# A change to a kernel

A Trainium2 kernel in raw Bass. Each change is traced through the code before it is run; then its result is given, and at the end why.

## The inputs

The reference program's inputs, by name, type and shape:

~~~text
x: float32 [16, 256, 256]
ctx_1024: float32 [16, 256, 256]
mask_BxSxS2_fk0: float32 [16, 256, 256]
L0_xattn_Wq: float32 [256, 256]
L0_xattn_bq: float32 [256]
L0_xattn_Wk: float32 [256, 256]
L0_xattn_bk: float32 [256]
L0_xattn_Wv: float32 [256, 256]
L0_xattn_bv: float32 [256]
L0_xattn_Wo: float32 [256, 256]
L0_xattn_bo: float32 [256]
L0_xattn_Wg: float32 [256, 256]
L0_xattn_bg: float32 [256]
L0_xattn_W1: float32 [1024, 256]
L0_xattn_b1: float32 [1024]
L0_xattn_W2: float32 [256, 1024]
L0_xattn_b2: float32 [256]
L0_xattn_g1: float32 [256]
L0_xattn_be1: float32 [256]
L0_xattn_g2: float32 [256]
L0_xattn_be2: float32 [256]
L1_xattn_ln1_s: float32 [256]
L1_xattn_ln1_b: float32 [256]
L1_xattn_sa_wq: float32 [256, 256]
L1_xattn_sa_wk: float32 [256, 256]
L1_xattn_sa_wv: float32 [256, 256]
L1_xattn_sa_wo: float32 [256, 256]
L1_xattn_ln2_s: float32 [256]
L1_xattn_ln2_b: float32 [256]
L1_xattn_ca_wq: float32 [256, 256]
L1_xattn_ca_wk: float32 [256, 256]
L1_xattn_ca_wv: float32 [256, 256]
L1_xattn_ca_wo: float32 [256, 256]
L1_xattn_ln3_s: float32 [256]
L1_xattn_ln3_b: float32 [256]
L1_xattn_mlp_w1: float32 [256, 1024]
L1_xattn_mlp_b1: float32 [1024]
L1_xattn_mlp_w2: float32 [1024, 256]
L1_xattn_mlp_b2: float32 [256]
~~~

## The kernel

This version passes the check below. Parts that the changes do not touch are left out, as marked.

~~~python
from contextlib import ExitStack
import concourse.bass as bass
from concourse import mybir
F32 = mybir.dt.float32
F32R = mybir.dt.float32r
BF16 = mybir.dt.bfloat16
ALU = mybir.AluOpType
ACT = mybir.ActivationFunctionType
AX_X = mybir.AxisListType.X
P = 128
B, S, D = 16, 256, 256
H, HD = 16, 16
FF = 1024
KC = D // P
TT = S // P
FT = FF // P
CH = 4
BLK = 32
NPASS = 3
MLP = (0, 2)
KEYED = (1, 2)
ALL = (0, 1, 2)
NTASK = NPASS * B
Q_PARTS = (0, 0, 1, 1, 0, 2)
K_PARTS = (0, 1, 0, 1, 2, 0)
NBLK = len(Q_PARTS)
ROWS = NBLK * HD
NSPLIT = 3
TOP = CH * NSPLIT
VW = HD + 1
HEAD = tuple(8 * (c // 2) + 2 * j + c % 2 for c in range(CH) for j in range(CH))
LN_EPS = (1e-5, 1e-6, 1e-6)
MASKED = 1e9
# ... lines 34 to 40 stand in the diff
LAG = 3
R_LAG, T_LAG, E_LAG = 6, 7, 8
PV_LAG = (8, 12, 12)
# ... lines 44 to 98 stand in the diff
            return es.enter_context(nc.sbuf_tensor(name, shape, dt))
        def sem(name):
            return es.enter_context(nc.semaphore(name))
        def ev(name, per=1, passes=ALL, credit=0):
            return Event(sem(name), per, passes, credit)
        def dev(name, dmas=1, passes=ALL, credit=0):
            return DmaEvent([sem(f"{name}_{i}") for i in range(2)], dmas, passes, credit)
# ... lines 106 to 120 stand in the diff
        ct_hl = sb("ct_hl", [P, 2, KC, S], F32R)
        ct_hi, ct_lo = ct_hl[:, 0], ct_hl[:, 1]
        q_f, k_f = sb("q_f", [P, KC, S]), sb("k_f", [P, KC, S])
        q_part, k_part = sb("q_part", [P, 3, KC, S], BF16), sb("k_part", [P, 3, KC, S], BF16)
        q_stack, k_stack = sb("q_stack", [ROWS + TOP, 2, H, S], BF16), sb("k_stack", [ROWS + TOP, 2, H, S], BF16)
        v_sb = sb("v_sb", [P, 2, TT, H, VW])
        prob = sb("prob", [P, 4, TT, S])
        neg_max = sb("neg_max", [P, 4, TT])
        top = sb("top", [P, 2, TT, CH])
        top_part = sb("top_part", [P, 2, TT, CH, NSPLIT], BF16)
# ... lines 131 to 137 stand in the diff
        rden = sb("rden", [P, CH, S // BLK])
        o_n = sb("o_n", [P, KC, S // BLK, BLK])
        o_f = sb("o_f", [P, KC, S])
# ... lines 141 to 153 stand in the diff
        m_ps = es.enter_context(nc.psum_tensor("m_ps", [P, 512], F32))
        d_ps = es.enter_context(nc.psum_tensor("d_ps", [P, 2, 512], F32))
        x_mid = nc.dram_tensor("x_mid", (2, B, S, D), F32, kind="Internal").ap()
        ct_kept = nc.dram_tensor("ct_kept", (B, P, 2, KC, S), F32, kind="Internal").ap()
        parts = nc.dram_tensor("parts", (2, 2, 3, KC, HD, H // KC, S), BF16, kind="Internal").ap()
        def tokens(dram):
            return dram.rearrange("(t p) d -> p t d", p=P)
        passed = sem("passed")
        const_landed, unit_landed = sem("const_landed"), sem("unit_landed")
        x_landed, res_landed = dev("x_landed"), dev("res_landed")
        ctx_landed, mask_landed = dev("ctx_landed", 1, (0,)), dev("mask_landed", 1, (0,))
        ct_stored, ct_landed = dev("ct_stored", 1, (0,)), dev("ct_landed", 1, (2,))
        q_written, k_written = dev("q_written", KC), dev("k_written", KC)
        stacked, stored = dev("stacked", 2 * NBLK), dev("stored", credit=1)
        xt_mm, ct_mm, x2t_mm = ev("xt_mm"), ev("ct_mm", 1, (0,)), ev("x2t_mm", 1, MLP)
        q_mm, k_mm, v_mm = ev("q_mm"), ev("k_mm"), ev("v_mm")
        s_mm, t_mm, pv_mm = ev("s_mm", H), ev("t_mm", H, (0,)), ev("pv_mm", CH)
        top_mm, st_mm = ev("top_mm", CH, KEYED), ev("st_mm", H, KEYED)
        proj_mm = ev("proj_mm")
        w1_mm, w2_mm = ev("w1_mm", 4, MLP), ev("w2_mm", 1, MLP)
        xt_f, ct_f, x2t_f = ev("xt_f"), ev("ct_f", 1, (0,)), ev("x2t_f", 1, MLP)
        q_done, k_done = ev("q_done"), ev("k_done")
        p_done, pt_even = ev("p_done", H, (0,)), ev("pt_even", H // 2, (0,))
        top_row, e_done = ev("top_row", CH, KEYED), ev("e_done", H, KEYED)
# ... lines 178 to 183 stand in the diff
        ot_h = ev("ot_h")
        q_p2, k_p2 = ev("q_p2"), ev("k_p2")
        v_done, u_done, pt_odd = ev("v_done"), ev("u_done", H), ev("pt_odd", H // 2, (0,))
# ... lines 187 to 189 left out
        x2_done, h_h, y_done = ev("x2_done"), ev("h_h", 4, MLP), ev("y_done", 1, MLP, credit=1)
        ln_rstd, ln2_rstd = ev("ln_rstd"), ev("ln2_rstd", 1, MLP)
        xt_l, ct_l, x2t_l, ot_l = ev("xt_l"), ev("ct_l", 1, (0,)), ev("x2t_l", 1, MLP), ev("ot_l")
        q_r, q_p3, k_r, k_p3 = ev("q_r"), ev("q_p3"), ev("k_r"), ev("k_p3")
# ... lines 194 to 199 stand in the diff
            t, ht = earlier_head(st, h, lag)
            return (t, ht) if has(t, passes) else (None, 0)
        def chunk_at(st, h, back=0):
# ... lines 203 to 207 left out
        def ring_free(eng, st, t, ht):
# ... lines 209 to 243 stand in the diff
                if st.s is not None and (st.s, h) in UNIT_LOAD_AT:
# ... lines 245 to 257 stand in the diff
                if h == 8 and has(st.prev, (0,)):
                    sp.wait_ge(ct_l.sem, ct_l.after(st.prev))
                    sp.sem_inc(passed, 1)
                    sp.dma_start(ct_kept[st.prev.b], ct_hl[:, :, :, :].bitcast(F32)).then_inc(ct_stored.of(st.prev), 16)
                if h == 0 and has(st.nxt, (0,)):
                    if st.prev:
                        sp.wait_ge(u_done.sem, u_done.after(st.prev))
                        sp.sem_inc(passed, 1)
# ... lines 266 to 274 stand in the diff
                    sp.dma_start(x_in[:, st.nxt2.par], tokens(source(st.nxt2))).then_inc(x_landed.of(st.nxt2), 16)
# ... lines 276 to 315 left out
                if h == 12 and has(st.cur, (0,)):
                    if st.prev:
                        sp.wait_ge(ct_mm.sem, ct_mm.after(st.prev))
                        sp.sem_inc(passed, 1)
                    sp.dma_start(c_in[:, :, :], tokens(ctx[st.cur.b])).then_inc(ctx_landed.of(st.cur), 16)
                if h == 15 and has(st.prev, (1,)):
# ... lines 322 to 340 stand in the diff
                for n, (lhs, rhs) in enumerate(terms):
                    last = mm(dst, lhs, rhs, start=(opens and n == 0), stop=(closes and n == len(terms) - 1))
                return last
            def flip(dst, src):
                for k in range(KC):
                    for t in range(TT):
# ... lines 347 to 357 stand in the diff
                if st.nxt:
                    pe.wait_ge(v_done.sem, v_done.after(st.nxt))
                elif has(st.old, MLP):
                    pe.wait_ge(h_done.sem, h_done.after(st.old))
                else:
                    pe.wait_ge(x2_done.sem, x2_done.after(st.old))
            def by_token(bank, sources, opens=True, closes=True):
# ... lines 365 to 372 stand in the diff
                if task.first:
                    pe.wait_ge(unit_hi, units[task.p] + 1)
                    pe.wait_ge(unit_lo, units[task.p] + 1)
            def scores(st, h):
# ... lines 377 to 379 left out
                before, hb = earlier_head(st, h, 2)
# ... lines 381 to 400 left out
            def top_rows(st, t, c):
# ... lines 402 to 407 left out
                for q in range(TT):
                    last = mm(o_ps[ROWS:ROWS + TOP, S + q * P:S + (q + 1) * P],
                              top_part[:, c % 2, q].rearrange("p j n -> p (j n)"), ident_bf[:, :],
                              start=True, stop=True, tile_position=(0, ROWS))
                last.then_inc(top_mm.sem, 1)
# ... lines 413 to 419 stand in the diff
                if has(before, KEYED):
                    pe.wait_ge(e_done.sem, e_done.after(before, hb + 1))
                elif before and h % 2:
                    pe.wait_ge(pt_odd.sem, pt_odd.after(before))
                elif before:
                    pe.wait_ge(pt_even.sem, pt_even.after(before))
                for k in range(TT):
                    lo = P if (t.p == 1 and k) else 0
                    last = mm(t_ps[:, h % 2, k * S:k * S + S - lo],
# ... lines 429 to 435 stand in the diff
                    pe.wait_ge(v_done.sem, v_done.after(t))
                    before = st.prev if t is st.cur else st.old
                else:
                    before = t
# ... lines 440 to 460 left out
            def slot(st, h):
# ... lines 462 to 476 left out
                if h == 2 and has(st.nxt):
                    weights(st.nxt, UNIT_QKV)
                    pe.wait_ge(xt_f.sem, xt_f.after(st.nxt))
                    pe.wait_ge(xt_l.sem, xt_l.after(st.nxt))
                    if st.old:
# ... lines 482 to 488 stand in the diff
                        pe.wait_ge(ct_landed.of(st.nxt), ct_landed.after(st.nxt))
# ... lines 490 to 497 stand in the diff
                        pe.wait_ge(x2t_f.sem, x2t_f.after(st.old))
# ... lines 499 to 501 left out
                if 5 <= h <= 8 and has(st.old, MLP):
# ... lines 503 to 523 left out
                    last.then_inc(w1_mm.sem, 1)
                if h == V_AT and has(st.nxt):
                    if has(st.old, MLP):
# ... lines 527 to 539 stand in the diff
                    pe.wait_ge(ot_l.sem, ot_l.after(t))
# ... lines 541 to 562 stand in the diff
                    if has(st.prev, (0,)):
                        pe.wait_ge(ct_f.sem, ct_f.after(st.prev))
                    elif has(st.old, MLP):
# ... lines 566 to 574 left out
                    values(st, t, c)
# ... lines 576 to 582 stand in the diff
                for b in range(2):
# ... lines 584 to 612 left out
            def slot(st, h):
# ... lines 614 to 619 left out
                if h == 2 and has(st.old, MLP):
                    act.wait_ge(x2t_mm.sem, x2t_mm.after(st.old))
# ... lines 622 to 628 stand in the diff
                    act.wait_ge(q_mm.sem, q_mm.after(st.nxt))
                    if st.cur:
                        act.wait_ge(q_p3.sem, q_p3.after(st.cur))
                        act.wait_ge(q_written.of(st.cur), q_written.after(st.cur))
# ... lines 633 to 657 left out
                if h == 5 and has(st.prev, (0,)):
# ... lines 659 to 665 left out
                    act.sem_inc(passed, 1)
                    nc.scalar.activation(ct_hi[:, :, :], turned, ACT.Copy)
                    nc.scalar.activation(tf_b[:, :, :], turned, ACT.Copy).then_inc(ct_f.sem, 1)
# ... lines 669 to 674 stand in the diff
                    for f in range(2):
                        c = C_B1 + FT * MLP.index(st.old.p) + 2 * n + f
                        last = nc.scalar.activation(h_f[:, n % 2, f, :], d_ps[:, n % 2, f * S:(f + 1) * S], ACT.Relu,
                                                    bias=cols_sb[:, c:c + 1])
# ... lines 679 to 694 left out
        @block.vector
# ... lines 696 to 702 stand in the diff
            v.tensor_copy(ident_bf[:, :], ident_sb[:, :]).then_inc(setup, 1)
            v.tensor_reduce(one_hot[ROWS:ROWS + TOP, :], ident_sb[ROWS:ROWS + TOP, ROWS:ROWS + TOP]
                            .rearrange("p (j n) -> p j n", n=NSPLIT), AX_X, ALU.add).then_inc(setup, 1)
            def score_guard(st, h):
                t = st.cur
                dve.wait_ge(s_mm.sem, s_mm.after(t, h + 1))
                if t.p == 2:
                    v.tensor_reduce(top[:, h // CH % 2, :, h % CH], s_ps[:, h % 2, :].rearrange("p (q k) -> p q k", q=TT),
# ... lines 711 to 728 stand in the diff
                for t in range(TT):
                    last = v.bn_stats(st_t[:, t, :], src[:, t, :])
                last.then_inc(done.sem, 1)
            def aggregate(task, st_t, mv_t, ve_t, eps, stats_done, mv_done, ve_done):
                dve.wait_ge(stats_done.sem, stats_done.after(task))
                dve.sem_inc(passed, 1)
                for t in range(TT):
                    last = v.bn_aggr(mv_t[:, t, :], st_t[:, t, :])
                last.then_inc(mv_done.sem, 1)
                dve.wait_ge(mv_done.sem, mv_done.after(task))
                v.tensor_scalar(ve_t[:, :], mv_t[:, :, 1], eps, None, ALU.add).then_inc(ve_done.sem, 1)
# ... lines 740 to 744 left out
            def slot(st, h):
# ... lines 746 to 789 left out
                if h == 9 and has(st.nxt2):
                    dve.wait_ge(x_landed.of(st.nxt2), x_landed.after(st.nxt2))
                    if st.nxt:
                        dve.wait_ge(ln_mv.sem, ln_mv.after(st.nxt))
                    statistics(x_in[:, st.nxt2.par], stats, ln_stats)
                if h == 10 and has(st.nxt2):
# ... lines 796 to 802 stand in the diff
                        dve.wait_ge(pv_mm.sem, pv_mm.after(st.prev))
                    for k in range(TT):
                        dst = v_sb[:, st.nxt.par, k, :, 0:HD]
                        src = d_ps[:, 1, k * D:(k + 1) * D].rearrange("p (h d) -> p h d", d=HD)
                        if st.nxt.p == 0:
                            bv = rows_sb[:, R_BV, :].rearrange("p (h d) -> p h d", d=HD)
# ... lines 809 to 815 left out
                if has(st.prev) and h == O_AT[st.prev.p] + 1:
                    t = st.prev
                    dve.wait_ge(proj_mm.sem, proj_mm.after(t))
                    if t.p == 0:
# ... lines 820 to 827 stand in the diff
                    t = st.prev
                    dve.wait_ge(x2_done.sem, x2_done.after(t))
                    if st.old:
                        dve.wait_ge(ln2_mv.sem, ln2_mv.after(st.old))
                    statistics(x2[:, t.par], stats2, ln2_stats)
# ... lines 833 to 851 stand in the diff
                if t and ht % 2:
                    dve.wait_ge(t_mm.sem, t_mm.after(t, ht + 1))
                    ring_free(dve, st, t, ht)
                    v.tensor_copy(prob_t[:, ht % 8], t_ps[:, 1, :]).then_inc(pt_odd.sem, 1)
                if st.s is not None:
                    for u in UNIT_AT.get((st.s, h), ()):
                        dve.wait_ge(unit_landed, 16 * (u + 1))
                        unit_users_done(dve, u)
                        _, place, hi, _ = unit_io(u)
                        v.tensor_copy(hi, place).then_inc(unit_hi, 1)
            dve.sem_inc(y_done.sem, 1)
            steps(dve, lambda st: [slot(st, h) for h in range(H)])
# ... lines 864 to 884 stand in the diff
                g.tensor_tensor(dst, a, b, ALU.subtract).then_inc(done, 1)
            def per_token(row):
                return rows_sb[:, row, :].unsqueeze(1).to_broadcast([P, TT, D])
            def top_split(st, t, c):
                pool.wait_ge(u_done.sem, u_done.after(t, CH * (c + 1)))
                before, cb = (t, c - 2) if c >= 2 else (st.prev if t is st.cur else st.old, c + 2)
                if has(before, KEYED):
                    pool.wait_ge(top_mm.sem, top_mm.after(before, cb + 1))
                src, part = top[:, c % 2], top_part[:, c % 2]
# ... lines 894 to 899 left out
                g.tensor_tensor(part[:, :, :, 2], top_rest[:, :, :], part[:, :, :, 1], ALU.subtract)\
                    .then_inc(top_3.sem, 1)
            def slot(st, h):
# ... lines 903 to 908 stand in the diff
                if h == 3 and has(st.old, MLP):
                    pool.wait_ge(x2t_f.sem, x2t_f.after(st.old))
                    sub(x2t_lo[:, :, :], tf_b[:, :, :], x2t_hi[:, :, :], x2t_l.sem)
# ... lines 912 to 935 left out
                if h == 12 and has(st.old, MLP):
                    pool.wait_ge(x2_hat_done.sem, x2_hat_done.after(st.old))
                    r = R_B2 + MLP.index(st.old.p)
                    g.tensor_tensor(x2[:, st.old.par], x2[:, st.old.par], per_token(r), ALU.add)\
                        .then_inc(x2b_done.sem, 1)
                if h == 10 and has(st.nxt2):
# ... lines 942 to 951 stand in the diff
                        _, place, hi, lo = unit_io(u)
                        sub(lo, place, hi, unit_lo)
            steps(pool, lambda st: [slot(st, h) for h in range(H)])
def kernel(**inputs):
# ... lines 956 to 959 left out
    l0 = {k[len("L0_xattn_"):]: v for k, v in a.items() if k.startswith("L0")}
    l1 = {k[len("L1_xattn_"):]: v for k, v in a.items() if k.startswith("L1")}
    none = np.zeros((D, D), np.float32)
    lanes = np.arange(D).reshape(KC, H // KC, HD).transpose(0, 2, 1).reshape(-1)
    wa = np.stack([
# ... lines 965 to 968 left out
    wm1 = np.stack([l0["W1"].T, l1["mlp_w1"]])
    wm2 = np.stack([l0["W2"].T, l1["mlp_w2"]])
# ... lines 971 to 977 stand in the diff
    nc = bacc.Bacc("TRN2", target_bir_lowering=False, num_devices=1)
    args = [nc.dram_tensor(k, v.shape, mybir.dt.from_np(v.dtype), kind="ExternalInput").ap() for k, v in arrays.items()]
    out = nc.dram_tensor("out", (B, S, D), F32, kind="ExternalOutput").ap()
# ... lines 981 to 983 left out
~~~

## The check

Each version is built for the chip and then run in the instruction-level simulator with its race detector on. The run must end, and the outputs must be finite and agree with the reference within bounds. A version can fail by a data race, a semaphore race, a deadlock, NaN or inf, wrong values, a read of memory that it has not written, or a refusal by the build. The simulator fills memory that was never written with NaN and refuses most reads of bytes that still belong to an earlier tile.

## Change 1, to the kernel above

~~~diff
--- before.py
+++ after.py
@@ -34,7 +34,7 @@
 HUGE = 3e38
 WQ, WK, WV, WO, WG = range(5)
 C_LN, C_LN2, C_BQ, C_BK, C_B1, NCOL = 0, 12, 20, 22, 24, 40
-R_BV, R_BO, R_BG, R_B2, NROW = 0, 1, 2, 3, 5
+R_BV, R_BO, R_B2, R_BG, NROW = 0, 1, 2, 4, 5
 UNITS = (("a", 0, (WQ, WK, WV)), ("a", 0, (WO, WG)), ("w1", 0, ()), ("w2", 0, ()),
          ("a", 1, (WQ, WK, WV)), ("a", 1, (WO,)), ("w1", 1, ()), ("w2", 1, ()),
          ("a", 2, (WQ, WK, WV)), ("a", 2, (WO,)))
@@ -44,55 +44,78 @@
 V_AT = 10
 NORM_AT = (6, 10, 10)
 UNIT_AT = {(-2, 14): (0,), (-1, 13): (1,), (0, 3): (2,), (0, 12): (3,),
-           (14, 12): (4,), (16, 13): (5,), (17, 9): (6,), (17, 14): (7,), (30, 12): (8,), (32, 13): (9,)}
-UNIT_LOAD_AT = {(-2, 2): 0, (-1, 0): 1, (-1, 14): 2, (0, 5): 3, (1, 0): 4, (15, 0): 5, (17, 1): 6, (17, 11): 7,
-                (18 - 1, 15): 8, (31, 0): 9}
+           (1, 5): (4,), (17, 2): (5,), (17, 10): (6,), (17, 15): (7,), (18, 9): (8,), (19, 3): (9,)}
+UNIT_LOAD_AT = {(-2, 2): 0, (-1, 0): 1, (-1, 14): 2, (0, 5): 3, (0, 14): 4, (16, 6): 5, (17, 4): 6, (17, 12): 7,
+                (18, 1): 8, (18, 12): 9}
 UNIT_QKV, UNIT_O = {0: 0, 1: 4, 2: 8}, {0: 1, 1: 5, 2: 9}
-GATE_AT, W2_AT = 12, (11, 12, 14)
+GATE_AT, W2_AT, W2_LATE = 12, (11, 12, 14), (5, 6, 8)
 O_AT = (13, 14, 13)
 UNIT_W1, UNIT_W2 = {0: 2, 2: 6}, {0: 3, 2: 7}
+LEAD = 4
+ORDER = ([(0, b) for b in range(B)] + [(1, b) for b in range(LEAD)]
+         + [t for b in range(B - LEAD) for t in ((1, LEAD + b), (2, b))] + [(2, b) for b in range(B - LEAD, B)])
+MIXED = B + LEAD
+PAIRS_0, PAIRS_1 = 2, MIXED + 5
 class Task:
-    def __init__(self, p, c, i=None):
-        self.p, self.c, self.i, self.par = p, c, i, c % 2
-        self.b = c if i is None else i * 2 + c
-        self.first = i is None and c == 0
+    def __init__(self, pos, i=None):
+        self.pos, self.i, self.par = pos, i, pos % 2
+        self.p, b = ORDER[pos] if pos >= 0 else (0, pos)
+        self.b = b if i is None else i * (2 if self.p == 0 else 1) + b
+        self.first = i is None and b == 0
+    def late(self):
+        return self.p == 2 and self.pos + 1 < NTASK and ORDER[self.pos + 1][0] == 1
+    def slope(self, passes):
+        if self.i is None:
+            return 0
+        return 2 * (0 in passes) if self.p == 0 else (1 in passes) + (2 in passes)
 class Step:
-    def __init__(self, s=None, p=0, j=0, i=None):
-        self.s = s
+    def __init__(self, s, i=None):
+        self.s = s if i is None else None
         def at(off):
-            if i is not None:
-                return Task(p, 2 + j + off, i)
-            return Task((s + off) // B, (s + off) % B) if 0 <= s + off < NTASK else None
+            return Task(s + off, i) if i is not None or 0 <= s + off < NTASK else None
         self.nxt2, self.nxt, self.cur = at(2), at(1), at(0)
         self.prev, self.old, self.older = at(-1), at(-2), at(-3)
+        self.w2 = None
+        if self.old and self.old.p in MLP and not self.old.late():
+            self.w2 = self.old
+        elif self.older and self.older.late():
+            self.w2 = self.older
+    def mlp_before(self, task):
+        pos = task.pos - 1
+        while pos >= 0 and ORDER[pos][0] not in MLP:
+            pos -= 1
+        return Task(pos, task.i) if pos >= 0 or task.i is not None else None
 def steps(eng, body):
-    for s in range(-2, 2):
+    for s in range(-2, PAIRS_0):
         body(Step(s))
-    for p in range(NPASS):
-        with eng.Fori(0, (B - 4) // 2) as i:
-            for j in range(2):
-                body(Step(p=p, j=j, i=i))
-        for s in range(B * p + B - 2, B * p + B + 2):
-            body(Step(s))
+    with eng.Fori(0, (B - 4) // 2) as i:
+        for j in range(2):
+            body(Step(PAIRS_0 + j, i))
+    for s in range(B - 2, PAIRS_1):
+        body(Step(s))
+    with eng.Fori(0, (NTASK - LEAD - 3 - PAIRS_1) // 2) as i:
+        for j in range(2):
+            body(Step(PAIRS_1 + j, i))
+    for s in range(NTASK - LEAD - 3, NTASK + 2):
+        body(Step(s))
 class Event:
     def __init__(self, sem, per=1, passes=ALL, credit=0):
         self.sem, self.per, self.passes, self.credit = sem, per, passes, credit
     def after(self, task, k=None):
-        before = B * sum(q < task.p for q in self.passes)
-        if task.p not in self.passes:
-            return before * self.per + self.credit
+        before = sum(p in self.passes for p, _ in ORDER[:task.pos]) if task.pos >= 0 else -(0 in self.passes)
         k = self.per if k is None else k
-        const = (before + task.c) * self.per + k + self.credit
-        return const if task.i is None else task.i * (2 * self.per) + const
+        const = before * self.per + (k if task.p in self.passes else 0) + self.credit
+        n = task.slope(self.passes)
+        return task.i * (n * self.per) + const if n else const
 class DmaEvent:
     def __init__(self, sems, dmas=1, passes=ALL, credit=0):
         self.sems, self.dmas, self.passes, self.credit = sems, dmas, passes, credit
     def of(self, task):
         return self.sems[task.par]
     def after(self, task):
-        before = B * sum(q < task.p for q in self.passes)
-        const = 16 * (self.dmas * ((before + task.c) // 2 + 1) + self.credit)
-        return const if task.i is None else task.i * (16 * self.dmas) + const
+        n = sum(p in self.passes for p, _ in ORDER[task.par:task.pos + 1:2]) if task.pos >= 0 else 0
+        const = 16 * (self.dmas * n + self.credit)
+        return task.i * (16 * self.dmas) + const if task.i is not None and task.p in self.passes else const
 def two_layers(nc, x, ctx, mask, wa, wm1, wm2, cols, rows, ident, out):
     with ExitStack() as es:
         def sb(name, shape, dt=F32):
@@ -106,15 +129,15 @@
         w_hi, w_lo = sb("w_hi", [P, 5, KC, D], F32R), sb("w_lo", [P, 5, KC, D], F32R)
         w1_hi, w1_lo = sb("w1_hi", [P, KC, FF], F32R), sb("w1_lo", [P, KC, FF], F32R)
         w2_hi, w2_lo = sb("w2_hi", [P, FT, D], F32R), sb("w2_lo", [P, FT, D], F32R)
-        stage = sb("stage", [P, KC * FF])
+        wx_hi, wx_lo = sb("wx_hi", [P, 3, KC, D], F32R), sb("wx_lo", [P, 3, KC, D], F32R)
         ident_sb = sb("ident_sb", [P, P])
         cols_sb = sb("cols_sb", [P, NCOL])
-        rows_sb = sb("rows_sb", [P, NROW, D])
+        rows_sb = sb("rows_sb", [P, NROW - 1, D])
         minus_half = sb("minus_half", [P, TT])
         x_in = sb("x_in", [P, 2, TT, D])
-        stats, mv, rstd = sb("stats", [P, TT, 6]), sb("mv", [P, TT, 2]), sb("rstd", [P, TT])
-        stats2, mv2, rstd2 = sb("stats2", [P, TT, 6]), sb("mv2", [P, TT, 2]), sb("rstd2", [P, TT])
-        ve, ve2 = sb("ve", [P, TT]), sb("ve2", [P, TT])
+        stats, mv = sb("stats", [P, TT, 6]), sb("mv", [P, TT, 2])
+        stats2, mv2 = sb("stats2", [P, TT, 6]), sb("mv2", [P, TT, 2])
+        rstd, rstd2 = sb("rstd", [P, TT]), sb("rstd2", [P, TT])
         tf_a, tf_b = sb("tf_a", [P, KC, S]), sb("tf_b", [P, KC, S])
         xt_hi, xt_lo = sb("xt_hi", [P, KC, S], F32R), sb("xt_lo", [P, KC, S], F32R)
         c_in = sb("c_in", [P, TT, D])
@@ -131,7 +154,6 @@
         top_rest = sb("top_rest", [P, TT, CH])
         zeros = sb("zeros", [P, TT, CH])
         ident_bf = sb("ident_bf", [P, P], BF16)
-        later = sb("later", [P, P], BF16)
         one_hot = sb("one_hot", [P, CH])
         prob_t = sb("prob_t", [P, 8, TT * S])
         o_q = sb("o_q", [P, CH, S // BLK, BLK])
@@ -141,13 +163,16 @@
         ot_hi, ot_lo = sb("ot_hi", [P, KC, S], F32R), sb("ot_lo", [P, KC, S], F32R)
         x_res = sb("x_res", [P, TT, D])
         x2 = sb("x2", [P, 2, TT, D])
-        x2_hat = sb("x2_hat", [P, TT, D])
         x2t_hi, x2t_lo = sb("x2t_hi", [P, KC, S], F32R), sb("x2t_lo", [P, KC, S], F32R)
-        h_f = sb("h_f", [P, 2, 2, S])
+        late = sb("late", [P, KC * FF])
+        h_f = late[:, 0:4 * S].rearrange("p (a f s) -> p a f s", a=2, f=2)
+        y_sb = late[:, 4 * S:6 * S].rearrange("p (t d) -> p t d", t=TT)
+        x2_hat = late[:, 6 * S:8 * S].rearrange("p (t d) -> p t d", t=TT)
         h_hi, h_lo = sb("h_hi", [P, FT, S], F32R), sb("h_lo", [P, FT, S], F32R)
-        y_sb = sb("y_sb", [P, TT, D])
+        gate_bias = late[:, 6 * S:7 * S]
         bias_sb = sb("bias_sb", [P, 2, TT, S])
-        causal = sb("causal", [P, TT, S])
+        causal, spill = bias_sb[:, 0, 0, :], bias_sb[:, 1]
+        later = bias_sb[:, 0, 1, 0:P // 2].bitcast(BF16)
         s_ps = es.enter_context(nc.psum_tensor("s_ps", [P, 2, 512], F32))
         t_ps = es.enter_context(nc.psum_tensor("t_ps", [P, 2, 512], F32))
         o_ps = es.enter_context(nc.psum_tensor("o_ps", [P, 512], F32))
@@ -178,6 +203,7 @@
         h_done = ev("h_done", 4, MLP)
         setup, chosen, zeroed = sem("setup"), sem("chosen"), sem("zeroed")
         causal_made, unit_hi, unit_lo = sem("causal_made"), sem("unit_hi"), sem("unit_lo")
+        later_made = sem("later_made")
         ln_stats, ln_mv, ln_ve, x_hat = ev("ln_stats"), ev("ln_mv"), ev("ln_ve"), ev("x_hat")
         ln2_stats, ln2_mv = ev("ln2_stats", 1, MLP), ev("ln2_mv", 1, MLP)
         ln2_ve, x2_hat_done = ev("ln2_ve", 1, MLP), ev("x2_hat_done", 1, MLP)
@@ -194,6 +220,8 @@
         res_done, x2b_done, h_l = ev("res_done", 1, (0,)), ev("x2b_done", 1, MLP), ev("h_l", 4, MLP)
         def has(task, passes=ALL):
             return task is not None and task.p in passes
+        def y_at(task):
+            return W2_LATE[-1] + 1 if task.late() else 15
         def earlier_head(st, h, back):
             return (st.cur, h - back) if h >= back else (st.prev, h - back + H)
         def head_at(st, h, lag, passes):
@@ -209,35 +237,47 @@
             back = (t, ht - 8) if ht >= 8 else (st.prev if t is st.cur else st.old, ht + 8)
             if back[0] and ht % CH < 2:
                 eng.wait_ge(pv_mm.sem, pv_mm.after(back[0], back[1] // CH + 1))
+        def placed(p, a, n=1):
+            if p == 1 and a < WO:
+                return wx_hi[:, a:a + n], wx_lo[:, a:a + n]
+            first = WG if p == 1 else a
+            return w_hi[:, first:first + n], w_lo[:, first:first + n]
         def unit_io(u):
             kind, p, which = UNITS[u]
+            place = late if u < 5 else prob.rearrange("p a q k -> p (a q k)")
             if kind == "a":
                 a, n = which[0], len(which)
-                dram = wa[p, a:a + n].rearrange("w (k p) n -> p (w k) n", p=P)
-                st = stage[:, 0:n * KC * D].rearrange("p (w n) -> p w n", n=D)
-                return dram, st, *(w[:, a:a + n].rearrange("p w k n -> p (w k) n") for w in (w_hi, w_lo))
+                return (wa[p, a:a + n].rearrange("w (k p) n -> p (w k) n", p=P),
+                        place[:, 0:n * KC * D].rearrange("p (w n) -> p w n", n=D),
+                        *(w.rearrange("p w k n -> p (w k) n") for w in placed(p, a, n)))
             if kind == "w1":
-                st = stage[:, :].rearrange("p (k n) -> p k n", k=KC)
+                st = place[:, :].rearrange("p (k n) -> p k n", k=KC)
                 return wm1[p].rearrange("(k p) n -> p k n", p=P), st, w1_hi[:, :, :], w1_lo[:, :, :]
-            st = stage[:, :].rearrange("p (k n) -> p k n", k=FT)
+            st = place[:, :].rearrange("p (k n) -> p k n", k=FT)
             return wm2[p].rearrange("(k p) n -> p k n", p=P), st, w2_hi[:, :, :], w2_lo[:, :, :]
         def unit_users_done(eng, u):
-            if u in (4, 8):
-                eng.wait_ge(v_mm.sem, v_mm.after(Task(u // 4 - 1, B - 1)))
+            last = Task(B - 1)
+            if u == 8:
+                eng.wait_ge(v_mm.sem, v_mm.after(last))
             if u in (5, 9):
-                eng.wait_ge(proj_mm.sem, proj_mm.after(Task(u // 4 - 1, B - 1)))
+                eng.wait_ge(proj_mm.sem, proj_mm.after(last))
             if u == 6:
-                eng.wait_ge(w1_mm.sem, w1_mm.after(Task(0, B - 1)))
+                eng.wait_ge(w1_mm.sem, w1_mm.after(last))
             if u == 7:
-                eng.wait_ge(w2_mm.sem, w2_mm.after(Task(0, B - 1)))
+                eng.wait_ge(w2_mm.sem, w2_mm.after(last))
         block = es.enter_context(nc.Block())
         @block.sync
         def _(sp):
             sp.dma_start(ident_sb[:, :], ident).then_inc(const_landed, 16)
             sp.dma_start(cols_sb[:, :], cols).then_inc(const_landed, 16)
-            sp.dma_start(rows_sb[:, :, :], rows.partition_broadcast(P)).then_inc(const_landed, 16)
+            sp.dma_start(rows_sb[:, :, :], rows[0:R_BG].partition_broadcast(P)).then_inc(const_landed, 16)
+            sp.dma_start(gate_bias, rows[R_BG].partition_broadcast(P)).then_inc(const_landed, 16)
             for par in range(2):
                 sp.sem_inc(stored.sems[par], 16)
+            def writers(task):
+                if task.i is None:
+                    return [Task(ORDER.index((task.p - 1, task.b)))]
+                return [Task(task.pos - 8, task.i), Task(task.pos - 7, task.i)]
             def source(task):
                 return x[task.b] if task.p == 0 else x_mid[task.p - 1, task.b]
             def slot(st, h):
@@ -245,13 +285,18 @@
                     u = UNIT_LOAD_AT[st.s, h]
                     if u:
                         sp.wait_ge(unit_hi, u)
+                        if u == 5:
+                            sp.sem_inc(passed, 1)
+                            sp.wait_ge(t_mm.sem, t_mm.after(Task(B - 1)))
+                            sp.sem_inc(passed, 1)
                         sp.wait_ge(unit_lo, u)
                     dram, place, _, _ = unit_io(u)
                     sp.dma_start(place, dram).then_inc(unit_landed, 16)
                 if h == 11 and has(st.nxt2, (2,)):
-                    kept = Task(0, st.nxt2.c, st.nxt2.i)
-                    sp.wait_ge(ct_stored.of(kept), ct_stored.after(kept))
-                    sp.sem_inc(passed, 1)
+                    if st.nxt2.first:
+                        for kept in (Task(B - 2), Task(B - 1)):
+                            sp.wait_ge(ct_stored.of(kept), ct_stored.after(kept))
+                            sp.sem_inc(passed, 1)
                     sp.wait_ge(v_mm.sem, v_mm.after(st.nxt))
                     sp.sem_inc(passed, 1)
                     sp.dma_start(ct_hl[:, :, :, :].bitcast(F32), ct_kept[st.nxt2.b]).then_inc(ct_landed.of(st.nxt2), 16)
@@ -266,9 +311,9 @@
                     sp.dma_start(bias_sb[:, st.nxt.par], tokens(mask[st.nxt.b])).then_inc(mask_landed.of(st.nxt), 16)
                 if h == 1 and has(st.nxt2):
                     if st.nxt2.p:
-                        writer = Task(st.nxt2.p - 1, st.nxt2.c, st.nxt2.i)
-                        sp.wait_ge(stored.of(writer), stored.after(writer))
-                        sp.sem_inc(passed, 1)
+                        for writer in writers(st.nxt2):
+                            sp.wait_ge(stored.of(writer), stored.after(writer))
+                            sp.sem_inc(passed, 1)
                     if has(st.cur):
                         sp.wait_ge(xt_mm.sem, xt_mm.after(st.cur))
                         sp.sem_inc(passed, 1)
@@ -322,19 +367,20 @@
                     sp.wait_ge(x2_done.sem, x2_done.after(st.prev))
                     sp.sem_inc(passed, 1)
                     sp.dma_start(tokens(x_mid[1, st.prev.b]), x2[:, st.prev.par]).then_inc(stored.of(st.prev), 16)
-                if h == 15 and has(st.old, MLP):
-                    sp.wait_ge(y_done.sem, y_done.after(st.old))
+                if st.w2 and h == y_at(st.w2):
+                    t = st.w2
+                    sp.wait_ge(y_done.sem, y_done.after(t))
                     sp.sem_inc(passed, 1)
-                    dst = x_mid[0, st.old.b] if st.old.p == 0 else out[st.old.b]
-                    sp.dma_start(tokens(dst), y_sb[:, :, :]).then_inc(stored.of(st.old), 16)
+                    dst = x_mid[0, t.b] if t.p == 0 else out[t.b]
+                    sp.dma_start(tokens(dst), y_sb[:, :, :]).then_inc(stored.of(t), 16)
             steps(sp, lambda st: [slot(st, h) for h in range(H)])
-            for b in (B - 2, B - 1):
-                sp.wait_ge(stored.of(Task(NPASS - 1, b)), stored.after(Task(NPASS - 1, b)))
+            for last in (Task(NTASK - 2), Task(NTASK - 1)):
+                sp.wait_ge(stored.of(last), stored.after(last))
                 sp.sem_inc(passed, 1)
         @block.tensor
         def _(pe):
             mm = nc.tensor.matmul
-            pe.wait_ge(const_landed, 48)
+            pe.wait_ge(const_landed, 64)
             pe.wait_ge(setup, 4)
             def product(dst, pairs, opens=True, closes=True):
                 terms = [t for lh, ll, rh, rl in pairs for t in ((lh, rh), (lh, rl), (ll, rh))]
@@ -347,11 +393,12 @@
                         last = nc.tensor.transpose(dst[:, k * S + t * P:k * S + (t + 1) * P],
                                                    src[:, t, k * P:(k + 1) * P], ident_sb[:, :])
                 return last
-            def features(bank, w, src_hi, src_lo):
+            def features(bank, p, a, src_hi, src_lo):
+                hi, lo = placed(p, a)
                 for m in range(KC):
                     c = slice(m * P, (m + 1) * P)
                     last = product(d_ps[:, bank, m * S:(m + 1) * S],
-                                   [(w_hi[:, w, k, c], w_lo[:, w, k, c], src_hi[:, k, :], src_lo[:, k, :])
+                                   [(hi[:, 0, k, c], lo[:, 0, k, c], src_hi[:, k, :], src_lo[:, k, :])
                                     for k in range(KC)])
                 return last
             def bank_1_free(st):
@@ -365,8 +412,8 @@
                 for t in range(TT):
                     c = slice(t * P, (t + 1) * P)
                     last = product(d_ps[:, bank, t * D:(t + 1) * D],
-                                   [(a_hi[:, k, c], a_lo[:, k, c], w_hi[:, w, k, :], w_lo[:, w, k, :])
-                                    for a_hi, a_lo, w in sources for k in range(KC)],
+                                   [(a_hi[:, k, c], a_lo[:, k, c], hi[:, 0, k, :], lo[:, 0, k, :])
+                                    for a_hi, a_lo, (hi, lo) in sources for k in range(KC)],
                                    opens and t == 0, closes and t == TT - 1)
                 return last
             def weights(task, units):
@@ -413,7 +460,7 @@
             def keyed_scores(st, t, h):
                 if h == 0 and t.first:
                     pe.wait_ge(chosen, 8)
-                    pe.wait_ge(causal_made, 5)
+                    pe.wait_ge(later_made, 2)
                 if h % CH == 0:
                     pe.wait_ge(top_row.sem, top_row.after(t, h // CH + 1))
                 before, hb = (t, h - 2) if h >= 2 else (st.prev if t is st.cur else st.old, h + H - 2)
@@ -429,7 +476,7 @@
                               k_stack[:, t.par, HEAD[h], k * P:(k + 1) * P],
                               q_stack[:, t.par, HEAD[h], lo:S], start=True, stop=t.p == 2)
                     if t.p == 1:
-                        last = mm(t_ps[:, h % 2, k * S:k * S + P], ident_bf[:, :], later[:, :], start=False, stop=True)
+                        last = mm(t_ps[:, h % 2, k * S:k * S + P], ident_bf[:, :], later, start=False, stop=True)
                 last.then_inc(st_mm.sem, 1)
             def values(st, t, c):
                 if c == 0:
@@ -482,7 +529,7 @@
                         pe.wait_ge(x2_done.sem, x2_done.after(st.old))
                     elif st.cur:
                         pe.wait_ge(v_done.sem, v_done.after(st.cur))
-                    features(1, WQ, xt_hi, xt_lo).then_inc(q_mm.sem, 1)
+                    features(1, st.nxt.p, WQ, xt_hi, xt_lo).then_inc(q_mm.sem, 1)
                 kv = (ct_hi, ct_lo) if has(st.nxt, (2,)) else (xt_hi, xt_lo)
                 if h == 3 and has(st.nxt):
                     if has(st.nxt, (2,)):
@@ -490,8 +537,8 @@
                     if st.cur:
                         pe.wait_ge(k_done.sem, k_done.after(st.cur))
                     if st.older:
-                        pe.wait_ge(y_done.sem, y_done.after(st.older))
-                    features(0, WK, *kv).then_inc(k_mm.sem, 1)
+                        pe.wait_ge(y_done.sem, y_done.after(st.older, 0 if st.older.late() else None))
+                    features(0, st.nxt.p, WK, *kv).then_inc(k_mm.sem, 1)
                 if h == 4 and has(st.prev, (0,)):
                     pe.wait_ge(ctx_landed.of(st.prev), ctx_landed.after(st.prev))
                     if st.old:
@@ -527,13 +574,13 @@
                         pe.wait_ge(h_done.sem, h_done.after(st.old))
                     else:
                         pe.wait_ge(q_done.sem, q_done.after(st.nxt))
-                    by_token(1, [(*kv, WV)]).then_inc(v_mm.sem, 1)
+                    by_token(1, [(*kv, placed(st.nxt.p, WV))]).then_inc(v_mm.sem, 1)
                 if h == GATE_AT and has(st.prev, (0,)):
                     weights(st.prev, UNIT_O)
                     pe.wait_ge(ct_f.sem, ct_f.after(st.prev))
                     pe.wait_ge(ct_l.sem, ct_l.after(st.prev))
                     bank_1_free(st)
-                    by_token(1, [(ct_hi, ct_lo, WG)], closes=False)
+                    by_token(1, [(ct_hi, ct_lo, placed(0, WG))], closes=False)
                 if has(st.prev) and h == O_AT[st.prev.p]:
                     t = st.prev
                     pe.wait_ge(ot_h.sem, ot_h.after(t))
@@ -541,22 +588,25 @@
                     if t.p:
                         weights(t, UNIT_O)
                         bank_1_free(st)
-                    by_token(1, [(ot_hi, ot_lo, WO)], opens=t.p > 0).then_inc(proj_mm.sem, 1)
-                if h in W2_AT and has(st.old, MLP):
-                    part = W2_AT.index(h)
+                    by_token(1, [(ot_hi, ot_lo, placed(t.p, WO))], opens=t.p > 0).then_inc(proj_mm.sem, 1)
+                at = (W2_LATE if st.w2.late() else W2_AT) if st.w2 else ()
+                if h in at:
+                    part = at.index(h)
                     if part == 0:
-                        weights(st.old, UNIT_W2)
-                        pe.wait_ge(h_done.sem, h_done.after(st.old, 3))
-                    pe.wait_ge(h_l.sem, h_l.after(st.old, min(part + 3, 4)))
+                        weights(st.w2, UNIT_W2)
+                        if st.w2.late():
+                            pe.wait_ge(k_done.sem, k_done.after(st.nxt))
+                        pe.wait_ge(h_done.sem, h_done.after(st.w2, 3))
+                    pe.wait_ge(h_l.sem, h_l.after(st.w2, min(part + 3, 4)))
                     terms = [(t, f, n) for t in range(TT) for f in range(FT) for n in range(3)]
-                    each = len(terms) // len(W2_AT)
+                    each = len(terms) // len(at)
                     for t, f, n in terms[part * each:(part + 1) * each]:
                         c = slice(t * P, (t + 1) * P)
                         lhs = (h_hi, h_hi, h_lo)[n][:, f, c]
                         rhs = (w2_hi, w2_lo, w2_hi)[n][:, f, :]
                         last = mm(d_ps[:, 0, t * D:(t + 1) * D], lhs, rhs, start=(f == 0 and n == 0),
                                   stop=(f == FT - 1 and n == 2))
-                    if part == len(W2_AT) - 1:
+                    if part == len(at) - 1:
                         last.then_inc(w2_mm.sem, 1)
                 if h == 13 and has(st.nxt2):
                     pe.wait_ge(x_hat.sem, x_hat.after(st.nxt2))
@@ -576,7 +626,7 @@
             steps(pe, lambda st: [slot(st, h) for h in range(H)])
         @block.scalar
         def _(act):
-            act.wait_ge(const_landed, 48)
+            act.wait_ge(const_landed, 64)
             act.wait_ge(setup, 5)
             for par in range(2):
                 heads = k_stack[ROWS:ROWS + TOP, par].rearrange("p (a j b) s -> p a j b s", a=2, b=2)
@@ -622,7 +672,7 @@
                     if has(st.old, (0,)):
                         act.wait_ge(ct_l.sem, ct_l.after(st.old))
                     else:
-                        act.wait_ge(x2t_l.sem, x2t_l.after(st.older if has(st.older, MLP) else Task(0, B - 1)))
+                        act.wait_ge(x2t_l.sem, x2t_l.after(st.older))
                     c = C_LN2 + 4 * MLP.index(st.old.p)
                     affine(x2t_hi, tf_b, c, c + 2, x2t_f)
                 if h == 3 and has(st.nxt):
@@ -669,6 +719,8 @@
                 if 6 <= h <= 9 and has(st.old, MLP):
                     n = h - 6
                     act.wait_ge(w1_mm.sem, w1_mm.after(st.old, n + 1))
+                    if st.old.first and n == 0:
+                        act.wait_ge(unit_lo, 5)
                     if n >= 2:
                         act.wait_ge(h_h.sem, h_h.after(st.old, n - 1))
                         act.wait_ge(h_l.sem, h_l.after(st.old, n - 1))
@@ -696,7 +748,7 @@
         def _(dve):
             v = nc.vector
             v.memset(o_ps[:, :], 0.0).then_inc(setup, 1)
-            dve.wait_ge(const_landed, 48)
+            dve.wait_ge(const_landed, 64)
             v.tensor_scalar(cols_sb[:, C_BQ:C_BQ + KC], cols_sb[:, C_BQ:C_BQ + KC], -0.25, None, ALU.mult)\
                 .then_inc(setup, 1)
             v.memset(v_sb[:, :, :, :, HD:VW], 1.0).then_inc(setup, 1)
@@ -711,18 +763,23 @@
                                     AX_X, ALU.min).then_inc(u_done.sem, 1)
                     return
                 before, hb = earlier_head(st, h, 4)
-                if has(before, (0,)):
+                if t.p == 1:
+                    dve.sem_inc(passed, 1)
+                    last, hb = earlier_head(st, h, 1)
+                    dve.wait_ge(u_done.sem, u_done.after(last, hb + 1))
+                if t.p == 0 and before:
                     dve.wait_ge(t_mm.sem, t_mm.after(before, hb + 1))
                 if h == 0 and t.p == 0:
                     dve.wait_ge(bias_done.sem, bias_done.after(t))
                 if h == 0 and t.first and t.p == 1:
-                    dve.wait_ge(causal_made, 3)
+                    dve.wait_ge(causal_made, 2)
                 dve.sem_inc(passed, 1)
                 for q in range(TT):
                     n = (q + 1) * P if t.p == 1 else S
-                    bias = causal[:, q, 0:n] if t.p == 1 else bias_sb[:, t.par, q, 0:n]
+                    bias = causal[:, S - n:S] if t.p == 1 else bias_sb[:, t.par, q, 0:n]
                     least = top[:, h // CH % 2, q, h % CH:h % CH + 1] if t.p == 1 else neg_max[:, h % 4, q:q + 1]
-                    last = v.tensor_tensor_reduce(prob[:, h % 4, q, 0:n], s_ps[:, h % 2, q * S:q * S + n], bias,
+                    shifted = spill[:, q, 0:n] if t.p == 1 else prob[:, h % 4, q, 0:n]
+                    last = v.tensor_tensor_reduce(shifted, s_ps[:, h % 2, q * S:q * S + n], bias,
                                                   1.0, HUGE, ALU.add, ALU.min, least)
                 last.then_inc(u_done.sem, 1)
             def statistics(src, st_t, done):
@@ -796,7 +853,7 @@
                     if st.nxt:
                         dve.wait_ge(x_hat.sem, x_hat.after(st.nxt))
                         dve.wait_ge(ln_rstd.sem, ln_rstd.after(st.nxt))
-                    aggregate(st.nxt2, stats, mv, ve, LN_EPS[st.nxt2.p], ln_stats, ln_mv, ln_ve)
+                    aggregate(st.nxt2, stats, mv, rstd, LN_EPS[st.nxt2.p], ln_stats, ln_mv, ln_ve)
                 if h == V_AT + 1 and has(st.nxt):
                     dve.wait_ge(v_mm.sem, v_mm.after(st.nxt))
                     if st.prev:
@@ -820,8 +877,10 @@
                         dve.wait_ge(res_done.sem, res_done.after(t))
                     else:
                         dve.wait_ge(res_landed.of(t), res_landed.after(t))
-                    if st.older:
+                    if has(st.older, (1,)):
                         dve.wait_ge(stored.of(st.older), stored.after(st.older))
+                    elif st.older:
+                        dve.wait_ge(y_done.sem, y_done.after(st.older))
                     v.tensor_tensor(x2[:, t.par], d_ps[:, 1, :].rearrange("p (t d) -> p t d", t=TT),
                                     x_res[:, :, :], ALU.add).then_inc(x2_done.sem, 1)
                 if h == 14 and has(st.prev, MLP):
@@ -833,19 +892,22 @@
                     if st.old:
                         dve.wait_ge(x2_hat_done.sem, x2_hat_done.after(st.old))
                         dve.wait_ge(ln2_rstd.sem, ln2_rstd.after(st.old))
-                    aggregate(t, stats2, mv2, ve2, LN_EPS[t.p], ln2_stats, ln2_mv, ln2_ve)
+                    aggregate(t, stats2, mv2, rstd2, LN_EPS[t.p], ln2_stats, ln2_mv, ln2_ve)
                 if h == 15 and has(st.prev, MLP):
                     dve.wait_ge(ln2_rstd.sem, ln2_rstd.after(st.prev))
                     if st.old:
                         dve.wait_ge(x2t_mm.sem, x2t_mm.after(st.old))
+                    if st.prev.first:
+                        dve.wait_ge(unit_lo, 5)
                     normalise(x2_hat, x2[:, st.prev.par], mv2, rstd2, x2_hat_done)
-                if h == 15 and has(st.old, MLP):
-                    dve.wait_ge(w2_mm.sem, w2_mm.after(st.old))
-                    dve.wait_ge(x2b_done.sem, x2b_done.after(st.old))
-                    if st.older:
-                        dve.wait_ge(stored.of(st.older), stored.after(st.older))
+                if st.w2 and h == y_at(st.w2):
+                    t, before = st.w2, st.mlp_before(st.w2)
+                    dve.wait_ge(w2_mm.sem, w2_mm.after(t))
+                    dve.wait_ge(x2b_done.sem, x2b_done.after(t))
+                    if before:
+                        dve.wait_ge(stored.of(before), stored.after(before))
                     v.tensor_tensor(y_sb[:, :, :], d_ps[:, 0, :].rearrange("p (t d) -> p t d", t=TT),
-                                    x2[:, st.old.par], ALU.add).then_inc(y_done.sem, 1)
+                                    x2[:, t.par], ALU.add).then_inc(y_done.sem, 1)
                 if has(st.cur):
                     score_guard(st, h)
                 t, ht = head_at(st, h, LAG, (0,))
@@ -864,21 +926,13 @@
         @block.gpsimd
         def _(pool):
             g = nc.gpsimd
-            g.memset(minus_half[:, :], -0.5).then_inc(causal_made, 1)
-            g.memset(causal[:, :, :], 0.0).then_inc(causal_made, 1)
-            pool.wait_ge(causal_made, 2)
-            g.affine_select(out=causal[:, :, :], in_=causal[:, :, :], compare_op=ALU.is_ge, fill=MASKED, base=0,
-                            pattern=[[P, TT], [-1, S]], channel_multiplier=1).then_inc(causal_made, 1)
-            g.memset(later[:, :], 0.0).then_inc(causal_made, 1)
-            pool.wait_ge(causal_made, 4)
-            g.affine_select(out=later[:, :], in_=later[:, :], compare_op=ALU.is_ge, fill=MASKED, base=0,
-                            pattern=[[1, P]], channel_multiplier=-1).then_inc(causal_made, 1)
+            g.memset(minus_half[:, :], -0.5).then_inc(zeroed, 1)
             g.memset(zeros[:, :, :], 0.0).then_inc(zeroed, 1)
-            pool.wait_ge(zeroed, 1)
-            pool.wait_ge(const_landed, 48)
-            g.tensor_tensor(rows_sb[:, R_BO, :], rows_sb[:, R_BO, :], rows_sb[:, R_BG, :], ALU.add)\
-                .then_inc(causal_made, 1)
-            pool.wait_ge(causal_made, 6)
+            pool.wait_ge(zeroed, 2)
+            pool.wait_ge(const_landed, 64)
+            g.tensor_tensor(rows_sb[:, R_BO, :], rows_sb[:, R_BO, :], gate_bias, ALU.add)\
+                .then_inc(zeroed, 1)
+            pool.wait_ge(zeroed, 3)
             def sub(dst, a, b, done):
                 if b.dtype == F32R:
                     b = b.bitcast(F32)
@@ -903,6 +957,16 @@
                 t, ht = head_at(st, h, CH, KEYED)
                 if t and ht % CH == 0:
                     top_split(st, t, ht // CH)
+                if st.s == B - 1 and h == 6:
+                    pool.wait_ge(u_done.sem, u_done.after(Task(B - 2)))
+                    g.memset(causal, 0.0).then_inc(causal_made, 1)
+                    pool.wait_ge(causal_made, 1)
+                    g.affine_select(out=causal, in_=causal, compare_op=ALU.is_ge, fill=MASKED, base=P,
+                                    pattern=[[-1, S]], channel_multiplier=1).then_inc(causal_made, 1)
+                    g.memset(later, 0.0).then_inc(later_made, 1)
+                    pool.wait_ge(later_made, 1)
+                    g.affine_select(out=later, in_=later, compare_op=ALU.is_ge, fill=MASKED, base=0,
+                                    pattern=[[1, P]], channel_multiplier=-1).then_inc(later_made, 1)
                 if h == 15 and has(st.nxt2):
                     pool.wait_ge(xt_f.sem, xt_f.after(st.nxt2))
                     sub(xt_lo[:, :, :], tf_a[:, :, :], xt_hi[:, :, :], xt_l.sem)
@@ -942,10 +1006,10 @@
                     pool.wait_ge(ln_ve.sem, ln_ve.after(st.nxt2))
                     if st.nxt:
                         pool.wait_ge(x_hat.sem, x_hat.after(st.nxt))
-                    g.tensor_tensor(rstd[:, :], ve[:, :], minus_half[:, :], ALU.pow).then_inc(ln_rstd.sem, 1)
+                    g.tensor_tensor(rstd[:, :], rstd[:, :], minus_half[:, :], ALU.pow).then_inc(ln_rstd.sem, 1)
                 if h == 14 and has(st.prev, MLP):
                     pool.wait_ge(ln2_ve.sem, ln2_ve.after(st.prev))
-                    g.tensor_tensor(rstd2[:, :], ve2[:, :], minus_half[:, :], ALU.pow).then_inc(ln2_rstd.sem, 1)
+                    g.tensor_tensor(rstd2[:, :], rstd2[:, :], minus_half[:, :], ALU.pow).then_inc(ln2_rstd.sem, 1)
                 if st.s is not None:
                     for u in UNIT_AT.get((st.s, h), ()):
                         pool.wait_ge(unit_hi, u + 1)
@@ -971,7 +1035,7 @@
     vectors = [l0["g1"], l0["be1"], l1["ln1_s"], l1["ln1_b"], l1["ln2_s"], l1["ln2_b"], l0["g2"], l0["be2"],
                l1["ln3_s"], l1["ln3_b"], l0["bq"][lanes], l0["bk"][lanes], l0["b1"], l1["mlp_b1"]]
     cols = np.concatenate([w.reshape(-1, P) for w in vectors]).T
-    rows = np.stack([l0["bv"], l0["bo"], l0["bg"], l0["b2"], l1["mlp_b2"]])
+    rows = np.stack([l0["bv"], l0["bo"], l0["b2"], l1["mlp_b2"], l0["bg"]])
     arrays = {"x": a["x"], "ctx": a["ctx_1024"], "mask": a["mask_BxSxS2_fk0"], "wa": wa, "wm1": wm1, "wm2": wm2,
               "cols": cols, "rows": rows, "ident": np.eye(P, dtype=np.float32)}
     arrays = {k: np.ascontiguousarray(v) for k, v in arrays.items()}
~~~

### Trace

1. Diff in order.
 - Constants: `R_B2=2`, `R_BG=4`. The unit cast and load slots move. `ORDER` interleaves passes 1 and 2 from position 20, and `late()`, `st.w2`, `mlp_before` and new loops appear.
 - `Event.after` and `DmaEvent.after` count over `ORDER`.
 - Buffers: `stage`, `ve`, `ve2`, `x2_hat`, `y_sb` and `h_f` go away or become views of `late`. `wx_hi`/`wx_lo` are new. `causal`, `later` and `spill` become views of `bias_sb`.
 - Units 5 to 9 are staged in `prob`; `placed` chooses weight slots.
 - sp: `writers`, the kept-context waits, and the y store at `y_at`.
 - pe: `placed` operands, the `W2_LATE` slots, and the bank 0 guard.
 - act and dve: `unit_lo` waits, pass 1 scores written to `spill`, and x2's slot wait changed from `stored` to `y_done` unless the older task is pass 1.
 - pool: the masks are built at step 15 and the gate bias is summed at the start.

2. Loops. `ORDER` has pass 0 at 0..15, pass 1 at 16..19, pairs at 20..43, and pass 2 at 44..47. The first `Fori` covers steps 2..13 (6 trips), then 14..24 are unrolled, then 8 trips cover 25..40, then 41..49. Every step from -2 to 49 appears once. In the second loop `at(-3)` to `at(2)` span 22..28, which alternate pass 1 and pass 2. On the last trip they span 36..42, still alternating. At step 2, `older` is `Task(-1, i)`. `y_done.after` gives -1+1+1 = 1, which the credit meets.

3. Is W2 run exactly once per MLP task? Late tasks are 21, 23, ..., 41. Step 24 has `old`=22 (pass 1) and `older`=21, so w2 is 21. Step 44 has `old`=42 and `older`=41. Step 45 has `old`=43, which is not late, so it takes the normal slots. Each task gets one slot. The K guard for a late older task uses `after(st.older, 0)`, which counts only earlier tasks, so it asks for nothing that comes later. The late W2 waits for `k_done` before writing bank 0. No cycle appears here.

4. Staging. Can `gate_bias` at columns 1536..1791 of `late` be overwritten early? Unit 0 fills columns 0..1535 and unit 1 fills 0..1023. Unit 2 fills 2048 columns but waits `unit_lo` 2, which pool increments after its `zeroed` 3 wait. That orders it. `h_f` and `x2_hat` start after `unit_lo` 5 (`if st.prev.first: dve.wait_ge(unit_lo, 5)`). Unit 4 is cast at (1, 5), before dve's slot (1, 15), so program order permits the wait.

5. Weights. Pass 1 QKV lives in `wx`. Pass 1 WO takes slot 4 after `proj_mm` of task 15, whose matmul comes at (16, 13), and its cast is at (17, 2). Units 6 and 7 wait for `w1_mm` and `w2_mm` of task 15, issued by (17, 8) and (17, 14), with casts at (17, 10) and (17, 15). Unit 8 refills slots 0..2 after `v_mm` 15. The `prob` staging starts at (16, 6) after all `t_mm` of task 15, and pass 1 now writes `spill` instead of `prob`. The placement is consistent.

6. Masks and rows. `causal` and `later` go into `bias_sb[:, 0]` after `u_done` of task 14, the last even pass 0 task. `spill` is parity 1, last read by task 15 on dve, and the new `u_done` wait covers its reuse. `causal[:, S - n:S]` with base P masks columns relative to the diagonal of each token tile. Rows 2 and 3 hold both `b2` vectors, and only `rows[0:4]` is loaded into the four-row tile. These are consistent.

7. Now the x2 wait. Before, `if st.older: dve.wait_ge(stored.of(st.older), ...)` guarded x2 for every pass. Now a pass 0 `older` is covered by `y_done` only. The x2 bytes are safe, since y was their reader. The question is whether the removed wait also kept stores on one `stored` semaphore apart.

8. Pass 0 only: y of t waits `stored.after(before)` with `before` = t-1, so store t-1 ends before store t begins. Stores on one parity are therefore ordered. Mixed phase: even positions are pass 1, and x2 waits `stored` of the older pass 1 task. Odd ones are pass 2, and y waits on the previous MLP store. Both chains hold. At the tail, 44 follows 42 through the pass 1 branch, and 45 follows 43 through y 44's wait on 43 (`before`).

9. The transition, step 17: `prev`=16 (pass 1), `old`=15, `older`=14 (pass 0). Store 14 was issued on sp at (16, 15) on `stored_0`. x2 for 16 is made at `O_AT[1] + 1` = 15 and for task 14 waits `y_done.after(14)`. In the same dve slot, y of 15 comes later in the code and has `before`=14: it waits `stored_0` for 16 × (8 + 1) = 144, as even positions 0..14 number 8 and the credit is 1.

10. On sp at (17, 15), the pass 1 block comes first: it waits `x2_done` of 16 and issues the `x_mid[1]` store with `then_inc(stored.of(st.prev), 16)`, also `stored_0`. What shows store 14 has completed by then? sp at (17, 1) waits the writer of position 19, which is task 3, on `stored_1`. The dve wait on 14 comes after x2 of 16. The printed unit loads wait only unit and `t_mm` semaphores. No printed wait on `stored_0` does it; sp's omitted range cannot be read.

11. `stored_0` stands at 128 before store 14, and dve waits for 144. The Trainium skill's DMA page states that completion is not FIFO per issuing engine, and that two DMAs sharing one semaphore can fill each other's count. If stores 14 and 16 can be in flight together, the 144 wait can be met by a mix of 14's and 16's increments. It guards y of 15 overwriting `y_sb`, which store 14 reads, so a data race on `y_sb` would follow from such a gap.

12. Is the pair 15 and 17 the same? x2 of 17 at step 18 waits `y_done` 15, not `stored`. The next dve wait there is for 17, from x2 of 19 at step 20. It needs the total of both, so only full completion meets it. The count of 15 is waited at step 24, after that, so this pair is harmless.

13. Weighing. Loops, staging and W2 placement hold on the printed lines. The removed `stored` wait leaves no printed `stored_0` wait for task 14's store ahead of task 16's store, which raises the same semaphore. A full step separates the two issues, so plain timing would usually hide it, but an ordering-based detector should object to the wait at 144. The ambiguous wait is expected first; the `y_sb` overlap is its consequence. The forecast is a semaphore race, with some doubt over the unprinted sp lines.

Verdict before the run: it fails with a semaphore race (chance of passing: 32 in 100).

### Result

The version passed the check. It also gave the right result on a Trainium2 chip.

## Why change 1 passed

A near version failed with a data race:

~~~text
RaceCondition: Single-core race (core 0)
WRITE(bias_sb) without proper synchronization with prior op READ(bias_sb) which is DVE instruction #1694, but this WRITE is only synchronized with DVE instructions through #1689.
Prior Instruction I-12949 : DVE TENSOR_TENSOR_REDUCE_ADD_MIN out=[dt.float32@prob_set+1536:[[2048, 128], [1, 256]], dt.float32@neg_max_set+6:[[8, 128], [1, 1]]] in=[dt.float32@s_ps_set+512:[[1024, 128], [1, 256]], dt.float32@bias_sb_set+512:[[1024, 128], [1, 256]], 300000000000000000000000000000000000000, 1] isa_opcode=174 verify=True op_name=TENSOR_TENSOR_REDUCE_ADD_MIN rd1_en=True subdim=0 shape=CustomDveShape.TTSS imm2=0.0 row=1 perf_max=0 stateful=False 
[cut]
~~~

From that version to this one:

~~~diff
--- before.py
+++ after.py
@@ -764,4 +764,8 @@
                     return
                 before, hb = earlier_head(st, h, 4)
+                if t.p == 1:
+                    dve.sem_inc(passed, 1)
+                    last, hb = earlier_head(st, h, 1)
+                    dve.wait_ge(u_done.sem, u_done.after(last, hb + 1))
                 if t.p == 0 and before:
                     dve.wait_ge(t_mm.sem, t_mm.after(before, hb + 1))
~~~

The easiest break is the new scratch. Pass 1 now writes its shifted scores to `spill`, and `causal, spill = bias_sb[:, 0, 0, :], bias_sb[:, 1]` puts that on the parity 1 mask. The earlier kernel wrote those scores to `prob`, so no pass 1 head wrote over a mask.

The near version lacks only the added wait. Its message names a WRITE of `bias_sb` after a READ by DVE #1694, ordered only through #1689. The read is at `bias_sb_set+512`, which is parity 1, `q` = 0. Outputs at `prob_set+1536` and `neg_max_set+6` mean `h % 4` = 3. Likely it is task 15's head 15, against task 16's first `spill` write; the message does not name the writer.

In this version `earlier_head(st, 0, 1)` gives task 15, head 15, and `dve.wait_ge(u_done.sem, u_done.after(last, hb + 1))` waits for all 16 of its heads. Later heads wait for the one before, which also covers reuse of `spill`.

The deciding rule comes from the message and the repair, whose only new wait stands before DVE's pass 1 `spill` writes: program order on DVE did not order this write after the read. The skill's Vector page says the same for read-after-write; this case is write-after-read.

The trace in hindsight. Step 13 went wrong: "an ordering-based detector should object to the wait at 144". The counts in steps 9 to 11 are right: `stored_0` is 16 + 7 × 16 = 128 before store 14, and the wait is 144. But no step established what the detector does with two stores on one sp queue, and step 10 itself left a range open. The run reported no such race. Step 13 noted that a full step separates the stores, yet ranked this first.

The DMA page's rule, that two DMAs in flight can fill each other's count, stands; the right chip result speaks for that run only and does not show that a harmful overlap is impossible.

Step 6 did reach the real risk: "the new `u_done` wait covers its reuse" is right, but it did not work out task 15, head 15. Working out `earlier_head(st, 0, 1)` would have shown the riskiest new overlap closed. The counts in the other recounted steps hold.

To carry over. When a change lays a scratch buffer over one that the same Vector engine read, work out the first reuse across the task boundary and find the completion wait that covers the last reader. A possible overlap of two DMAs on one semaphore should be weighed apart from whether the checker will report it.
